# A change to a kernel

A Trainium2 kernel in Tile for eight cores. Each change is traced through the code before it is run; then its result is given, and at the end why.

## The reference

~~~python
import numpy as np
import jax
import jax.numpy as jnp
def _softmax(x, axis=-1):
    return jax.nn.softmax(x, axis=axis)
def _gelu(x):
    return jax.nn.gelu(x, approximate=True)
def _silu(x):
    return jax.nn.silu(x)
def _sigmoid(x):
    return jax.nn.sigmoid(x)
def _layernorm(x, axis=-1, eps=1e-05):
    m = jnp.mean(x, axis=axis, keepdims=True)
    v = jnp.var(x, axis=axis, keepdims=True)
    return (x - m) / jnp.sqrt(v + eps)
def _scatter_add(tgt, idx, src, axis=0):
    return tgt.at[idx].add(src)
def _segment_sum(src, seg, n):
    return jax.ops.segment_sum(src, seg, n)
kernel_name = 'mk_seq_preln_d1_jaxref_r4_d991a8'
def setup_float32(seed: int=0):
    np.random.seed(seed)
    _w = jnp.asarray
    def _L0_attn_setup():
        import jax, jax.numpy as jnp
        import numpy as np
        D_MODEL = 256
        N_HEADS = 16
        D_K = D_MODEL // N_HEADS
        THETA = 10000.0
        def _rope(x, pos):
            half = D_K // 2
            inv_freq = THETA ** (-jnp.arange(0, half, dtype=jnp.float32) * 2.0 / D_K)
            ang = pos[:, None].astype(jnp.float32) * inv_freq[None, :]
            cos, sin = (jnp.cos(ang), jnp.sin(ang))
            x1, x2 = (x[..., 0::2], x[..., 1::2])
            r1 = x1 * cos - x2 * sin
            r2 = x1 * sin + x2 * cos
            out = jnp.stack([r1, r2], axis=-1).reshape(x.shape)
            return out
        key = jax.random.key(0)
        ks = jax.random.split(key, 5)
        b, s = (4, 512)
        sc = 1.0 / np.sqrt(D_MODEL)
        return {'x': jax.random.normal(ks[0], (b, s, D_MODEL), dtype=jnp.float32), 'Wq': jax.random.normal(ks[1], (D_MODEL, D_MODEL), dtype=jnp.float32) * sc, 'Wk': jax.random.normal(ks[2], (D_MODEL, D_MODEL), dtype=jnp.float32) * sc, 'Wv': jax.random.normal(ks[3], (D_MODEL, D_MODEL), dtype=jnp.float32) * sc, 'Wo': jax.random.normal(ks[4], (D_MODEL, D_MODEL), dtype=jnp.float32) * sc}
    _L0_attn_in = _L0_attn_setup()
    def _L0_ffn_setup():
        import jax, jax.numpy as jnp
        import numpy as np
        INT8_MAX = 127.0
        def _absmax_scale(x, axes):
            amax = jnp.max(jnp.abs(x), axis=axes, keepdims=True)
            return jnp.maximum(amax, 1e-12) / INT8_MAX
        key = jax.random.key(0)
        k1, k2 = jax.random.split(key)
        lhs = jax.random.normal(k1, (4, 2048, 256), dtype=jnp.float32)
        rhs = jax.random.normal(k2, (256, 256), dtype=jnp.float32)
        return {'lhs': lhs, 'rhs': rhs}
    _L0_ffn_in = _L0_ffn_setup()
    _d = {'L0_attn_x': _L0_attn_in['x'], 'L0_attn_Wq': _L0_attn_in['Wq'], 'L0_attn_Wk': _L0_attn_in['Wk'], 'L0_attn_Wv': _L0_attn_in['Wv'], 'L0_attn_Wo': _L0_attn_in['Wo'], 'L0_ffn_rhs': _L0_ffn_in['rhs']}
    _x0 = _d['L0_attn_x']
    _d['L0_attn_x'] = jax.random.normal(jax.random.fold_in(jax.random.key(0), 1), (8, 1024, 256), dtype=_x0.dtype)
    del _x0
    return _d
def reference_float32(L0_attn_x, L0_attn_Wq, L0_attn_Wk, L0_attn_Wv, L0_attn_Wo, L0_ffn_rhs):
    def _L0_attn_ref(x, Wq, Wk, Wv, Wo):
        import jax, jax.numpy as jnp
        import numpy as np
        D_MODEL = 256
        N_HEADS = 16
        D_K = D_MODEL // N_HEADS
        THETA = 10000.0
        def _rope(x, pos):
            half = D_K // 2
            inv_freq = THETA ** (-jnp.arange(0, half, dtype=jnp.float32) * 2.0 / D_K)
            ang = pos[:, None].astype(jnp.float32) * inv_freq[None, :]
            cos, sin = (jnp.cos(ang), jnp.sin(ang))
            x1, x2 = (x[..., 0::2], x[..., 1::2])
            r1 = x1 * cos - x2 * sin
            r2 = x1 * sin + x2 * cos
            out = jnp.stack([r1, r2], axis=-1).reshape(x.shape)
            return out
        b, s, _ = x.shape
        pos = jnp.arange(s)
        def split_heads(t):
            return t.reshape(b, s, N_HEADS, D_K).transpose(0, 2, 1, 3).reshape(b * N_HEADS, s, D_K)
        q = split_heads(x @ Wq.T)
        k = split_heads(x @ Wk.T)
        v = split_heads(x @ Wv.T)
        q = _rope(q, pos)
        k = _rope(k, pos)
        score = jnp.einsum('bqd,bkd->bqk', q, k)
        causal = jnp.tril(jnp.ones((s, s), dtype=bool))
        score = jnp.where(causal[None], score, -jnp.inf)
        attn = jax.nn.softmax(score / jnp.sqrt(jnp.float32(D_K)), axis=-1)
        out = jnp.einsum('bqk,bkd->bqd', attn, v)
        out = out.reshape(b, N_HEADS, s, D_K).transpose(0, 2, 1, 3).reshape(b, s, D_MODEL)
        return out @ Wo.T
    def _L0_ffn_ref(lhs, rhs):
        import jax, jax.numpy as jnp
        import numpy as np
        INT8_MAX = 127.0
        def _absmax_scale(x, axes):
            amax = jnp.max(jnp.abs(x), axis=axes, keepdims=True)
            return jnp.maximum(amax, 1e-12) / INT8_MAX
        lhs_scale = _absmax_scale(lhs, (2,))
        rhs_scale = _absmax_scale(rhs, (0,))
        q_lhs = jnp.clip(jnp.round(lhs / lhs_scale), -INT8_MAX, INT8_MAX).astype(jnp.int8)
        q_rhs = jnp.clip(jnp.round(rhs / rhs_scale), -INT8_MAX, INT8_MAX).astype(jnp.int8)
        acc = jax.lax.dot_general(q_lhs, q_rhs, (((2,), (0,)), ((), ())), preferred_element_type=jnp.int32)
        return acc.astype(jnp.float32) * lhs_scale * rhs_scale
    x = L0_attn_x
    x = x + _L0_attn_ref(_layernorm(x, axis=-1), L0_attn_Wq, L0_attn_Wk, L0_attn_Wv, L0_attn_Wo)
    x = x + _L0_ffn_ref(_layernorm(x, axis=-1), L0_ffn_rhs)
    return x
_drawn_inputs = setup_float32
def setup_float32(seed=0):
    import zlib
    import numpy as np
    out = dict(_drawn_inputs(seed))
    spreads = {}
    factors = {}
    for name, (base, spread) in spreads.items():
        noise = np.random.default_rng([zlib.crc32(name.encode()), seed]).standard_normal(out[name].shape)
        drawn = base * np.exp(spread * noise) if base else spread * noise
        out[name] = jnp.asarray(drawn.astype(out[name].dtype))
    for name, factor in factors.items():
        out[name] = (out[name] * factor).astype(out[name].dtype)
    return out
def setup_inputs():
    return {k: jnp.asarray(v).astype(jnp.bfloat16) for k, v in setup_float32(0).items()}
def reference(**inputs):
    out = reference_float32(**{k: v.astype(jnp.float32) for k, v in inputs.items()})
    return jax.tree.map(lambda v: v.astype(jnp.bfloat16), out)
~~~

## The kernel

This version passes the check below. Lines that stand in the diff are not repeated here, as marked.

~~~python
import ml_dtypes
import numpy as np
import concourse.bass as bass
from concourse import mybir
from concourse.libnrt import PhysicalAddress, get_dma_mask_from_physical, logical_to_physical_core_id
BF = mybir.dt.bfloat16
F32 = mybir.dt.float32
ACTF = mybir.ActivationFunctionType
ALU = mybir.AluOpType
AX = mybir.AxisListType
ENG = mybir.EngineType
S = 1024
D = 256
H = 16
DK = 16
MAGIC = 12582912.0
def input_shard_spec():
    return {"L0_attn_x": (("core_a", "core_b", "hbm"), None, None)}
def _consts():
    sel = np.zeros((128, 256), np.float32)
    for h in range(8):
        for r in range(16):
            col = (h // 4) * 128 + 32 * (h % 4) + r
            sel[16 * h + r, col] = 1.0
            if r % 2 == 0:
                sel[16 * h + r + 1, col + 16] = -1.0
            else:
                sel[16 * h + r - 1, col + 16] = 1.0
    mdup = np.zeros((128, 128), np.float32)
    for i in range(4):
        for r in range(16):
            for a in (0, 16):
                for b in (0, 16):
                    mdup[32 * i + a + r, 32 * i + b + r] = 1.0
    ident = np.eye(128, dtype=np.float32)
    half = DK // 2
    inv = (10000.0 ** (-np.arange(half, dtype=np.float32) * np.float32(2.0) / np.float32(DK))).astype(np.float32)
    ang = np.arange(S, dtype=np.float32)[:, None] * inv[None, :]
    cos, sin = np.cos(ang), np.sin(ang)
    tab = np.zeros((128, S), np.float32)
    for i in range(4):
        for r in range(16):
            tab[32 * i + r] = cos[:, r // 2]
            tab[32 * i + 16 + r] = sin[:, r // 2]
    c1 = np.concatenate([sel, mdup, ident], 1).astype(ml_dtypes.bfloat16)
    return c1, tab.astype(ml_dtypes.bfloat16)
def kernel(tc, ins, outs):
    nc = tc.nc
    x = ins["L0_attn_x"]
    out = outs[0]
    c1_np, tab_np = _consts()
    c1_d = nc.inline_tensor(c1_np, name="c1const")
    tab_d = nc.inline_tensor(tab_np, name="ropetab")
    from contextlib import ExitStack
# ... lines 55 to 90 stand in the diff
            for hf in range(2):
# ... lines 92 to 101 stand in the diff
                for rt in range(2):
# ... lines 103 to 151 stand in the diff
            ps = psM.tile([128, 2, 2, 128], BF, name="ps", tag="M")
            for ct in range(2):
                for dt in range(2):
                    nc.tensor.transpose(ps[:, ct, dt, :], rhs[:, dt, ct * 128:(ct + 1) * 128], ident)
            rt = T([128, 2, 256], F32, "rhsT")
            nc.vector.tensor_copy(out=rt[:], in_=ps[:].rearrange("p a b c -> p a (b c)"))
            am = T([128, 2], F32, "rham")
            nc.vector.tensor_reduce(out=am[:], in_=rt[:], axis=AX.X, op=ALU.max, apply_absolute_value=True)
            sc = T([128, 2], F32, "rhsc")
            nc.vector.tensor_scalar(out=sc[:], in0=am[:], scalar1=1e-12, scalar2=1.0 / 127.0, op0=ALU.max, op1=ALU.mult)
            inv = T([128, 2], F32, "rhinv")
            nc.vector.reciprocal(out=inv[:], in_=sc[:])
            qt = T([128, 2, 256], F32, "rhq")
            qb = T([128, 2, 256], BF, "rhqb")
# ... lines 166 to 286 stand in the diff
                node = arm.node_id_4
                phys0 = logical_to_physical_core_id(base, node)
                if r:
                    pa = PhysicalAddress.from_phys(phys0, node_id=node)
                    cc.remote_dma(land[c][:, r, :, :], obs[c][:], remote_sem=cc.sems[c], pid=pa.pnc, routing_id=pa.rid, dma_engine_mask=get_dma_mask_from_physical(arm.pa.phys, phys0))
                else:
                    if c == 0:
# ... lines 294 to 317 stand in the diff
~~~

## The check

Each version is built for the chip and then run in the instruction-level simulator with its race detector on. The run must end, and the outputs must be finite and agree with the reference within bounds. A version can fail by a data race, a semaphore race, a deadlock, NaN or inf, wrong values, a read of memory that it has not written, or a refusal by the build. The simulator fills memory that was never written with NaN and refuses most reads of bytes that still belong to an earlier tile. Tile gives a tile its slot at its first write; tiles of one tag take their slots in the order in which the code first writes them, while other ready work may be reordered; a deadlock over slots is found when the kernel is built. The race detector takes semaphore waits and drains, with what follows from them, as order. Queue order serves between TensorE's matmuls and transposes, except in the row-tile case below; on another engine it does not order a compute instruction's write after an earlier compute instruction's read, whatever the distance. It also counts as data races, when nothing orders them, two engines on one PSUM bank and 32-partition quadrant, reads included; two matmuls from different row tiles of one tiling mode into one bank and quadrant; and two Pool instructions in which different Q7 cores both read or both write the same 16 partitions, the cores being counted from each operand's start partition. A wait on an engine's compute instruction covers its earlier compute instructions. Most reads of SBUF or PSUM bytes last written under another tensor's name are refused, padding included.

## Change 1, to the kernel above

~~~diff
--- before.py
+++ after.py
@@ -55,36 +55,50 @@
     with ExitStack() as st:
         cp = st.enter_context(tc.sbuf_pool(name="consts", bufs=1))
         wk = st.enter_context(tc.sbuf_pool(name="work", bufs=2))
-        pp = st.enter_context(tc.sbuf_pool(name="probs", bufs=6))
+        pp = st.enter_context(tc.sbuf_pool(name="probs", bufs=10))
         psS = st.enter_context(tc.psum_pool(name="psS", bufs=3))
         psA = st.enter_context(tc.psum_pool(name="psA", bufs=1))
         psM = st.enter_context(tc.psum_pool(name="psM", bufs=1))
         dp = st.enter_context(tc.tile_pool(name="dram", bufs=1, space=bass.MemoryType.DRAM))
         def T(shape, dt, name):
             return cp.tile(shape, dt, name=name)
-        xs = [T([128, 4, D], BF, f"x{t}") for t in range(2)]
+        xs = [T([128, 2, D], BF, f"x{t}") for t in range(4)]
         c1 = T([128, 512], BF, "c1")
         tab = T([128, S], BF, "tab")
+        rhs = T([128, 2, D], BF, "rhs")
+        W = {n: T([128, 2, D], BF, n) for n in ("Wq", "Wk", "Wv", "Wo")}
         xf = x[:, :, :].flatten_outer_dims()
-        for t in range(2):
-            nc.sync.dma_start(out=xs[t][:], in_=xf[t * 512:(t + 1) * 512, :].rearrange("(t p) d -> p t d", p=128))
-            if t == 0:
-                nc.sync.dma_start(out=c1[:], in_=c1_d[:, :])
-        W = {}
-        for n in ("Wq", "Wk", "Wv", "Wo"):
-            W[n] = T([128, 2, D], BF, n)
-            nc.scalar.dma_start(out=W[n][:], in_=ins["L0_attn_" + n][:, :].rearrange("(t p) d -> p t d", p=128))
-        nc.sync.dma_start(out=tab[:], in_=tab_d[:, :])
-        rhs = T([128, 2, D], BF, "rhs")
-        nc.sync.dma_start(out=rhs[:], in_=ins["L0_ffn_rhs"][:, :].rearrange("(t p) d -> p t d", p=128))
+        def loadx(eng, t):
+            eng.dma_start(out=xs[t][:], in_=xf[t * 256:(t + 1) * 256, :].rearrange("(t p) d -> p t d", p=128))
+        def loadw(eng, dst, src):
+            eng.dma_start(out=dst[:], in_=src[:, :].rearrange("(t p) d -> p t d", p=128))
+        loadx(nc.sync, 0)
+        loadw(nc.scalar, W["Wq"], ins["L0_attn_Wq"])
+        nc.sync.dma_start(out=c1[:], in_=c1_d[:, :])
+        loadw(nc.scalar, W["Wk"], ins["L0_attn_Wk"])
+        nc.sync.dma_start(out=tab[:, 0:512], in_=tab_d[:, 0:512])
+        loadx(nc.sync, 1)
+        loadw(nc.sync, W["Wv"], ins["L0_attn_Wv"])
+        nc.sync.dma_start(out=tab[:, 512:], in_=tab_d[:, 512:])
+        loadx(nc.sync, 2)
+        loadx(nc.sync, 3)
+        loadw(nc.sync, W["Wo"], ins["L0_attn_Wo"])
+        loadw(nc.sync, rhs, ins["L0_ffn_rhs"])
         sel = c1[:, 0:256]
         mdup = c1[:, 256:384]
         ident = c1[:, 384:512]
+        warm = T([128, 512], BF, "warm")
+        nc.vector.memset(warm[:], 0.0)
         mhalf = T([128, 4], F32, "mhalf")
         nc.gpsimd.memset(mhalf[:], -0.5)
-        vaug = [T([128, 4, H, 32], BF, f"vaug{t}") for t in range(2)]
-        for t in range(2):
+        actw = T([128, 1], BF, "actw")
+        nc.scalar.activation(out=actw[:], in_=warm[:, 0:1], func=ACTF.Exp)
+        vaug = [T([128, 2, H, 32], BF, f"vaug{t}") for t in range(4)]
+        for t in range(4):
             nc.gpsimd.memset(vaug[t][:, :, :, 16:32], 1.0)
+        wps = psM.tile([128, 512], F32, name="wps", tag="M")
+        for _ in range(8):
+            nc.tensor.matmul(wps[:], lhsT=warm[:, 0:128], rhs=warm[:], start=True, stop=True)
         wT = {}
         for n in ("Wq", "Wk"):
             ps = psS.tile([128, 2, 512], F32, name="ps", tag="S")
@@ -92,10 +106,7 @@
                 for rt in range(2):
                     nc.tensor.matmul(ps[:, hf, rt * 256:(rt + 1) * 256], lhsT=W[n][:, rt, hf * 128:(hf + 1) * 128], rhs=sel, start=True, stop=True)
             wT[n] = T([128, 2, 512], BF, n + "T")
-            if n == "Wq":
-                nc.scalar.copy(out=wT[n][:], in_=ps[:])
-            else:
-                nc.vector.tensor_copy(out=wT[n][:], in_=ps[:])
+            nc.scalar.copy(out=wT[n][:], in_=ps[:])
         def prep_plain(n):
             ps = psM.tile([128, 2, 2, 128], BF, name="ps", tag="M")
             for hf in range(2):
@@ -103,49 +114,56 @@
                     nc.tensor.transpose(ps[:, hf, rt, :], W[n][:, rt, hf * 128:(hf + 1) * 128], ident)
             wT[n] = T([128, 2, 256], BF, n + "T")
             nc.vector.tensor_copy(out=wT[n][:], in_=ps[:].rearrange("p a b c -> p a (b c)"))
-        qe = [[T([128, 2, 512], BF, f"qe{g}{t}") for t in range(2)] for g in range(4)]
-        ks = [[T([128, 512], BF, f"ks{g}{t}") for t in range(2)] for g in range(4)]
-        xTs = [T([128, 2, 512], BF, f"xT{t}") for t in range(2)]
-        def prologue(th):
-            stats = wk.tile([128, 4, 6], F32, name="stats", tag="pst")
-            mv = wk.tile([128, 4, 2], F32, name="mv", tag="pmv")
-            rstd = wk.tile([128, 4], F32, name="rstd", tag="prs")
-            xh = wk.tile([128, 4, D], BF, name="xh", tag="pxh")
-            for t in range(4):
-                nc.vector.bn_stats(out=stats[:, t, :], in_=xs[th][:, t, :])
+        qe = [[T([128, 2, 256], BF, f"qe{g}{t}") for t in range(4)] for g in range(4)]
+        ks = [[T([128, 256], BF, f"ks{g}{t}") for t in range(4)] for g in range(4)]
+        xTs = [T([128, 2, 256], BF, f"xT{t}") for t in range(4)]
+        def prologue(c):
+            early = c < 2
+            stats = wk.tile([128, 2, 6], F32, name="stats", tag="pst")
+            mv = wk.tile([128, 2, 2], F32, name="mv", tag="pmv")
+            rstd = wk.tile([128, 2], F32, name="rstd", tag="prs")
+            xh = wk.tile([128, 2, D], BF, name="xh", tag="pxh")
+            for t in range(2):
+                nc.vector.bn_stats(out=stats[:, t, :], in_=xs[c][:, t, :])
                 nc.vector.bn_aggr(out=mv[:, t, :], in_=stats[:, t, :])
-            ve = wk.tile([128, 4], F32, name="ve", tag="pve")
+            ve = wk.tile([128, 2], F32, name="ve", tag="pve")
             nc.vector.tensor_scalar(out=ve[:], in0=mv[:, :, 1], scalar1=1e-5, scalar2=None, op0=ALU.add)
-            nc.gpsimd.tensor_tensor(out=rstd[:], in0=ve[:], in1=mhalf[:], op=ALU.pow)
-            for t in range(4):
-                nc.vector.tensor_scalar(out=xh[:, t, :], in0=xs[th][:, t, :], scalar1=mv[:, t, 0:1], scalar2=rstd[:, t:t + 1], op0=ALU.subtract, op1=ALU.mult)
-            pt = psM.tile([128, 2, 512], BF, name="pt", tag="M")
-            for t in range(4):
+            nc.gpsimd.tensor_tensor(out=rstd[:], in0=ve[:], in1=mhalf[:, 0:2], op=ALU.pow)
+            for t in range(2):
+                nc.vector.tensor_scalar(out=xh[:, t, :], in0=xs[c][:, t, :], scalar1=mv[:, t, 0:1], scalar2=rstd[:, t:t + 1], op0=ALU.subtract, op1=ALU.mult)
+            yield
+            xT = xTs[c]
+            pt = psM.tile([128, 2, 256], BF, name="pt", tag="M")
+            for t in range(2):
                 for hf in range(2):
                     nc.tensor.transpose(pt[:, hf, t * 128:(t + 1) * 128], xh[:, t, hf * 128:(hf + 1) * 128], ident)
-            xT = xTs[th]
-            (nc.scalar.copy if th == 0 else nc.vector.tensor_copy)(out=xT[:], in_=pt[:])
+            (nc.scalar.copy if c == 0 else nc.vector.tensor_copy)(out=xT[:], in_=pt[:])
+            yield
+            tb = tab[:, c * 256:(c + 1) * 256].unsqueeze(1).to_broadcast([128, 2, 256])
             for g in range(4):
-                ps = psS.tile([128, 2, 512], F32, name="ps", tag="S")
+                if early:
+                    ps = psS.tile([128, 2, 512], F32, name="ps", tag="S")[:, 0, :].rearrange("p (a q) -> p a q", a=2)
+                else:
+                    ps = psM.tile([128, 2, 256], F32, name="ps", tag="M")[:]
                 for a, n in enumerate(("Wq", "Wk")):
                     for hf in range(2):
                         nc.tensor.matmul(ps[:, a, :], lhsT=wT[n][:, hf, g * 128:(g + 1) * 128], rhs=xT[:, hf, :], start=hf == 0, stop=hf == 1)
-                tb = tab[:, th * 512:(th + 1) * 512].unsqueeze(1).to_broadcast([128, 2, 512])
-                nc.vector.tensor_tensor(out=qe[g][th][:], in0=ps[:], in1=tb, op=ALU.mult)
-                kp = psM.tile([128, 512], F32, name="kp", tag="M")
-                nc.tensor.matmul(kp[:], lhsT=mdup, rhs=qe[g][th][:, 1, :], start=True, stop=True)
-                if th == 0:
-                    nc.scalar.copy(out=ks[g][th][:], in_=kp[:])
-                else:
-                    nc.vector.tensor_copy(out=ks[g][th][:], in_=kp[:])
+                nc.vector.tensor_tensor(out=qe[g][c][:], in0=ps, in1=tb, op=ALU.mult)
+                yield
+                kp = psM.tile([128, 256], F32, name="kp", tag="M")
+                nc.tensor.matmul(kp[:], lhsT=mdup, rhs=qe[g][c][:, 1, :], start=True, stop=True)
+                (nc.scalar.copy if c == 0 else nc.vector.tensor_copy)(out=ks[g][c][:], in_=kp[:])
+                yield
                 if g == 0:
-                    if th == 0:
-                        prep_plain("Wv")
-                    ps = psS.tile([128, 2, 512], F32, name="ps", tag="S")
-                    for tt in range(4):
+                    if early:
+                        ps = psS.tile([128, 2, 512], F32, name="ps", tag="S")[:, 0, :].rearrange("p (a q) -> p a q", a=2)
+                    else:
+                        ps = psM.tile([128, 2, 256], F32, name="ps", tag="M")[:]
+                    for tt in range(2):
                         for hf in range(2):
-                            nc.tensor.matmul(ps[:, tt // 2, (tt % 2) * 256:(tt % 2 + 1) * 256], lhsT=xT[:, hf, tt * 128:(tt + 1) * 128], rhs=wT["Wv"][:, hf, :], start=hf == 0, stop=hf == 1)
-                    nc.vector.tensor_copy(out=vaug[th][:, :, :, 0:16], in_=ps[:].rearrange("p a (b h d) -> p (a b) h d", b=2, h=H))
+                            nc.tensor.matmul(ps[:, tt, :], lhsT=xT[:, hf, tt * 128:(tt + 1) * 128], rhs=wT["Wv"][:, hf, :], start=hf == 0, stop=hf == 1)
+                    nc.vector.tensor_copy(out=vaug[c][:, :, :, 0:16], in_=ps.rearrange("p b (h d) -> p b h d", h=H))
+                    yield
         qrhs = T([128, 2, D], BF, "qrhs")
         rsc = T([128, D], F32, "rsc")
         def prep_ffn():
@@ -166,121 +184,162 @@
             for ct in range(2):
                 nc.vector.tensor_scalar(out=qt[:, ct, :], in0=rt[:, ct, :], scalar1=inv[:, ct:ct + 1], scalar2=MAGIC, op0=ALU.mult, op1=ALU.add)
             nc.vector.tensor_scalar(out=qb[:], in0=qt[:], scalar1=MAGIC, scalar2=None, op0=ALU.subtract)
-            nc.vector.tensor_scalar(out=qb[:], in0=qb[:], scalar1=127.0, scalar2=-127.0, op0=ALU.min, op1=ALU.max)
-            ps2 = psM.tile([128, 2, 2, 128], BF, name="ps2", tag="M")
-            for ct in range(2):
-                for dt in range(2):
-                    nc.tensor.transpose(ps2[:, dt, ct, :], qb[:, ct, dt * 128:(dt + 1) * 128], ident)
-            nc.vector.tensor_copy(out=qrhs[:], in_=ps2[:].rearrange("p a b c -> p a (b c)"))
             sc2 = T([128, 2], F32, "rhsc2")
             nc.vector.tensor_scalar(out=sc2[:], in0=sc[:], scalar1=1.0 / 127.0, scalar2=None, op0=ALU.mult)
             scd = dp.tile([2, 128], F32, name="scd")
             nc.sync.dma_start(out=scd[:, :].rearrange("t p -> p t"), in_=sc2[:])
             nc.sync.dma_start(out=rsc[:], in_=scd[:, :].flatten().partition_broadcast(128))
-        accT = [[T([128, 256], BF, f"accT{b}{g}") for g in range(4)] for b in range(2)]
-        def attention(c):
-            th, qo = c // 2, (c % 2) * 256
+            yield
+            ps2 = psM.tile([128, 2, 2, 128], BF, name="ps2", tag="M")
+            for ct in range(2):
+                for dt in range(2):
+                    nc.tensor.transpose(ps2[:, dt, ct, :], qb[:, ct, dt * 128:(dt + 1) * 128], ident)
+            nc.vector.tensor_scalar(out=qrhs[:], in0=ps2[:].rearrange("p a b c -> p a (b c)"), scalar1=127.0, scalar2=-127.0, op0=ALU.min, op1=ALU.max)
+            yield
+        CH = [[0, 1], [2, 3], [4, 5], [6], [7]]
+        accT = [[T([128, 128 * len(q)], BF, f"accT{c}{g}") for g in range(4)] for c, q in enumerate(CH)]
+        def unit_list(c):
+            q = CH[c]
+            nq = 128 * len(q)
+            units, cur, off = [], [], 0
+            for kt in range(q[-1] + 1):
+                lo = 128 if (len(q) == 2 and kt == q[1]) else 0
+                if off + nq - lo > 512:
+                    units.append(cur)
+                    cur, off = [], 0
+                cur.append((kt, lo, nq - lo, off))
+                off += nq - lo
+            units.append(cur)
+            return units
+        class Step:
+            pass
+        steps = []
+        for c in range(len(CH)):
+            ul = unit_list(c)
             for g in range(4):
-                acc = psA.tile([128, 256], F32, name="acc", tag="A")
-                for pr in range(2):
-                    for j in range(c + 1):
-                        diag = j == c
-                        sp = psS.tile([128, 2, 512], F32, name="sp", tag="S")
-                        pt = pp.tile([128, 2, 512], BF, name="pt", tag="P")
-                        for b in range(2):
-                            kt = 2 * j + b
-                            for hh in range(2):
-                                i = pr * 2 + hh
-                                lo = 128 if diag and b else 0
-                                n = 256 - lo
-                                nc.tensor.matmul(
-                                    sp[:, hh, b * 256:b * 256 + n],
-                                    lhsT=ks[g][kt // 4][32 * i:32 * i + 32, (kt % 4) * 128:(kt % 4 + 1) * 128],
-                                    rhs=qe[g][th][32 * i:32 * i + 32, 0, qo + lo:qo + 256],
-                                    start=True, stop=True)
-                        w = 384 if diag else 512
-                        nc.scalar.activation(out=pt[:, :, 0:w], in_=sp[:, :, 0:w], func=ACTF.Exp, scale=0.25)
-                        if diag:
-                            pv = pt[:].rearrange("p h (b q) -> p h b q", b=2)[:, :, :, 0:128]
-                            nc.gpsimd.affine_select(out=pv, in_=pv, pattern=[[0, 2], [0, 2], [1, 128]], compare_op=ALU.is_ge, fill=0.0, base=0, channel_multiplier=-1)
-                        for b in range(2):
-                            kt = 2 * j + b
-                            for hh in range(2):
-                                i = pr * 2 + hh
-                                h = g * 4 + i
-                                lo = 128 if diag and b else 0
-                                n = 256 - lo
-                                nc.tensor.matmul(
-                                    acc[32 * i:32 * i + 32, lo:256],
-                                    lhsT=vaug[kt // 4][:, kt % 4, h, :],
-                                    rhs=pt[:, hh, b * 256:b * 256 + n],
-                                    start=(j == 0 and b == 0), stop=(diag and b == 1))
-                nc.vector.tensor_copy(out=accT[c % 2][g][:], in_=acc[:])
-        obs = [T([128, 2, D], BF, f"ob{c}") for c in range(4)]
+                for k, u in enumerate(ul):
+                    s = Step()
+                    s.c, s.g, s.u, s.first, s.last, s.pts = c, g, u, k == 0, k == len(ul) - 1, [None, None]
+                    steps.append(s)
+        def qap(g, i, q0, n):
+            t, o = q0 // 256, q0 % 256
+            return qe[g][t][32 * i:32 * i + 32, 0, o:o + n]
+        def QK(s, pr):
+            sp = psS.tile([128, 2, 512], F32, name="sp", tag="S")
+            pt = pp.tile([128, 2, 512], BF, name="pt", tag="P")
+            s.pts[pr] = pt
+            q = CH[s.c]
+            for kt, lo, n, off in s.u:
+                for hh in range(2):
+                    i = pr * 2 + hh
+                    nc.tensor.matmul(
+                        sp[:, hh, off:off + n],
+                        lhsT=ks[s.g][kt // 2][32 * i:32 * i + 32, (kt % 2) * 128:(kt % 2 + 1) * 128],
+                        rhs=qap(s.g, i, q[0] * 128 + lo, n),
+                        start=True, stop=True)
+            w = s.u[-1][3] + s.u[-1][2]
+            nc.scalar.activation(out=pt[:, :, 0:w], in_=sp[:, :, 0:w], func=ACTF.Exp, scale=0.25)
+            if s.last:
+                if len(q) == 2:
+                    pv = pt[:].rearrange("p h (b q) -> p h b q", b=2)[:, :, :, 0:128]
+                    pat = [[0, 2], [0, 2], [1, 128]]
+                else:
+                    o = s.u[-1][3]
+                    pv = pt[:, :, o:o + 128]
+                    pat = [[0, 2], [1, 128]]
+                nc.gpsimd.affine_select(out=pv, in_=pv, pattern=pat, compare_op=ALU.is_ge, fill=0.0, base=0, channel_multiplier=-1)
+        accs = {}
+        def PV(s):
+            nq = 128 * len(CH[s.c])
+            if s.first:
+                accs[s.g] = psA.tile([128, 256], F32, name="acc", tag="A")
+            acc = accs[s.g]
+            for k, (kt, lo, n, off) in enumerate(s.u):
+                for i in range(4):
+                    nc.tensor.matmul(
+                        acc[32 * i:32 * i + 32, lo:lo + n],
+                        lhsT=vaug[kt // 2][:, kt % 2, s.g * 4 + i, :],
+                        rhs=s.pts[i // 2][:, i % 2, off:off + n],
+                        start=(s.first and k == 0), stop=(s.last and k == len(s.u) - 1))
+            if s.last:
+                nc.vector.tensor_copy(out=accT[s.c][s.g][:], in_=acc[:, 0:nq])
+        obs = [T([128, len(q), D], BF, f"ob{c}") for c, q in enumerate(CH)]
         def post(c):
-            at = psM.tile([128, 2, 512], BF, name="at", tag="M")
-            for t in range(2):
+            nt = len(CH[c])
+            W2 = 128 * nt
+            at = psM.tile([128, nt, 512], BF, name="at", tag="M")
+            for t in range(nt):
                 for g in range(4):
-                    nc.tensor.transpose(at[:, t, g * 128:(g + 1) * 128], accT[c % 2][g][:, t * 128:(t + 1) * 128], ident)
+                    nc.tensor.transpose(at[:, t, g * 128:(g + 1) * 128], accT[c][g][:, t * 128:(t + 1) * 128], ident)
             av = at[:].rearrange("p t (h e) -> p (t h) e", e=32)
-            rec = wk.tile([128, 32, 1], F32, name="rec", tag="rec")
+            rec = wk.tile([128, 16 * nt, 1], F32, name="rec", tag="rec")
             nc.vector.reciprocal(out=rec[:], in_=av[:, :, 16:17])
-            o = wk.tile([128, 32, 16], BF, name="o", tag="o")
-            nc.vector.tensor_tensor(out=o[:], in0=av[:, :, 0:16], in1=rec[:].to_broadcast([128, 32, 16]), op=ALU.mult)
-            ov = o[:].rearrange("p (t a h) e -> p t a (h e)", t=2, a=2)
-            ot = psM.tile([128, 2, 256], BF, name="ot", tag="M")
-            for t in range(2):
+            o = wk.tile([128, 16 * nt, 16], BF, name="o", tag="o")
+            nc.vector.tensor_tensor(out=o[:], in0=av[:, :, 0:16], in1=rec[:].to_broadcast([128, 16 * nt, 16]), op=ALU.mult)
+            yield
+            ov = o[:].rearrange("p (t a h) e -> p t a (h e)", t=nt, a=2)
+            ot = psM.tile([128, 2, W2], BF, name="ot", tag="M")
+            for t in range(nt):
                 for a in range(2):
                     nc.tensor.transpose(ot[:, a, t * 128:(t + 1) * 128], ov[:, t, a, :], ident)
-            oT = wk.tile([128, 2, 256], BF, name="oT", tag="oT")
+            oT = wk.tile([128, 2, W2], BF, name="oT", tag="oT")
             nc.vector.tensor_copy(out=oT[:], in_=ot[:])
-            y = psM.tile([128, 2, D], F32, name="y", tag="M")
-            for t in range(2):
+            yield
+            y = psM.tile([128, nt, D], F32, name="y", tag="M")
+            for t in range(nt):
                 for a in range(2):
                     nc.tensor.matmul(y[:, t, :], lhsT=oT[:, a, t * 128:(t + 1) * 128], rhs=wT["Wo"][:, a, :], start=a == 0, stop=a == 1)
-            x1 = wk.tile([128, 2, D], F32, name="x1", tag="x1")
-            nc.vector.tensor_tensor(out=x1[:], in0=y[:], in1=xs[c // 2][:, (c % 2) * 2:(c % 2) * 2 + 2, :], op=ALU.add)
-            st6 = wk.tile([128, 2, 6], F32, name="st6", tag="st6")
-            mv = wk.tile([128, 2, 2], F32, name="mv2", tag="mv2")
-            for t in range(2):
+            x1 = wk.tile([128, nt, D], F32, name="x1", tag="x1")
+            q0 = CH[c][0]
+            nc.vector.tensor_tensor(out=x1[:], in0=y[:], in1=xs[q0 // 2][:, q0 % 2:q0 % 2 + nt, :], op=ALU.add)
+            st6 = wk.tile([128, nt, 6], F32, name="st6", tag="st6")
+            mv = wk.tile([128, nt, 2], F32, name="mv2", tag="mv2")
+            for t in range(nt):
                 nc.vector.bn_stats(out=st6[:, t, :], in_=x1[:, t, :])
                 nc.vector.bn_aggr(out=mv[:, t, :], in_=st6[:, t, :])
-            ve = wk.tile([128, 2], F32, name="ve2", tag="ve2")
-            rstd = wk.tile([128, 2], F32, name="rstd2", tag="rstd2")
+            ve = wk.tile([128, nt], F32, name="ve2", tag="ve2")
+            rstd = wk.tile([128, nt], F32, name="rstd2", tag="rstd2")
             nc.vector.tensor_scalar(out=ve[:], in0=mv[:, :, 1], scalar1=1e-5, scalar2=None, op0=ALU.add)
-            nc.gpsimd.tensor_tensor(out=rstd[:], in0=ve[:], in1=mhalf[:, 0:2], op=ALU.pow)
-            d = wk.tile([128, 2, D], F32, name="d", tag="d")
-            for t in range(2):
+            nc.gpsimd.tensor_tensor(out=rstd[:], in0=ve[:], in1=mhalf[:, 0:nt], op=ALU.pow)
+            d = wk.tile([128, nt, D], F32, name="d", tag="d")
+            for t in range(nt):
                 nc.vector.tensor_scalar(out=d[:, t, :], in0=x1[:, t, :], scalar1=mv[:, t, 0:1], scalar2=None, op0=ALU.subtract)
-            am = wk.tile([128, 2], F32, name="am", tag="am")
+            am = wk.tile([128, nt], F32, name="am", tag="am")
             nc.vector.tensor_reduce(out=am[:], in_=d[:], axis=AX.X, op=ALU.max, apply_absolute_value=True)
-            aml = wk.tile([128, 2], F32, name="aml", tag="aml")
+            aml = wk.tile([128, nt], F32, name="aml", tag="aml")
             nc.vector.tensor_tensor(out=aml[:], in0=am[:], in1=rstd[:], op=ALU.mult)
             nc.vector.tensor_scalar(out=aml[:], in0=aml[:], scalar1=1e-12, scalar2=None, op0=ALU.max)
-            qs = wk.tile([128, 2], F32, name="qs", tag="qs")
+            qs = wk.tile([128, nt], F32, name="qs", tag="qs")
             nc.vector.reciprocal(out=qs[:], in_=aml[:])
             nc.vector.scalar_tensor_tensor(out=qs[:], in0=qs[:], scalar=127.0, in1=rstd[:], op0=ALU.mult, op1=ALU.mult)
-            qf = wk.tile([128, 2, D], F32, name="qf", tag="qf")
-            qb = wk.tile([128, 2, D], BF, name="qb", tag="qb")
-            for t in range(2):
+            qf = wk.tile([128, nt, D], F32, name="qf", tag="qf")
+            qb = wk.tile([128, nt, D], BF, name="qb", tag="qb")
+            for t in range(nt):
                 nc.vector.tensor_scalar(out=qf[:, t, :], in0=d[:, t, :], scalar1=qs[:, t:t + 1], scalar2=MAGIC, op0=ALU.mult, op1=ALU.add)
             nc.vector.tensor_scalar(out=qb[:], in0=qf[:], scalar1=MAGIC, scalar2=None, op0=ALU.subtract)
-            qt = psM.tile([128, 2, 256], BF, name="qt", tag="M")
-            for t in range(2):
+            yield
+            yield
+            yield
+            qt = psM.tile([128, 2, W2], BF, name="qt", tag="M")
+            for t in range(nt):
                 for a in range(2):
                     nc.tensor.transpose(qt[:, a, t * 128:(t + 1) * 128], qb[:, t, a * 128:(a + 1) * 128], ident)
-            qT = wk.tile([128, 2, 256], BF, name="qT", tag="qT")
+            qT = wk.tile([128, 2, W2], BF, name="qT", tag="qT")
             nc.vector.tensor_scalar(out=qT[:], in0=qt[:], scalar1=127.0, scalar2=-127.0, op0=ALU.min, op1=ALU.max)
-            f = psM.tile([128, 2, D], F32, name="f", tag="M")
-            for t in range(2):
+            yield
+            f = psM.tile([128, nt, D], F32, name="f", tag="M")
+            for t in range(nt):
                 for a in range(2):
                     nc.tensor.matmul(f[:, t, :], lhsT=qT[:, a, t * 128:(t + 1) * 128], rhs=qrhs[:, a, :], start=a == 0, stop=a == 1)
-            fs = wk.tile([128, 2, D], F32, name="fs", tag="fs")
-            for t in range(2):
+            fs = wk.tile([128, nt, D], F32, name="fs", tag="fs")
+            for t in range(nt):
                 nc.vector.scalar_tensor_tensor(out=fs[:, t, :], in0=f[:, t, :], scalar=aml[:, t:t + 1], in1=rsc[:], op0=ALU.mult, op1=ALU.mult)
             nc.vector.tensor_tensor(out=obs[c][:], in0=fs[:], in1=x1[:], op=ALU.add)
-        land = [T([128, 8, 2, D], BF, f"land{c}") for c in range(4)]
+            yield
+        land = [T([128, 8, len(q), D], BF, f"land{c}") for c, q in enumerate(CH)]
         def send(cc, c):
+            nt = len(CH[c])
+            q0 = CH[c][0]
             for arm in tc.SwitchCoreId([ENG.Pool, ENG.SP], n=256):
                 r = arm.logical % 8
                 base = arm.logical - r
@@ -294,24 +353,76 @@
                         cc.wait_entry_barrier(synchronizes=[land[0][:]])
                     n = sum(bin(get_dma_mask_from_physical(logical_to_physical_core_id(base + q, node), phys0)).count("1") for q in range(1, 8))
                     cc.wait_inc(cc.sems[c], n, acquire=[land[c][:]])
-                    nc.sync.dma_start(out=out[0, c * 256:(c + 1) * 256, :].rearrange("(t p) d -> p t d", p=128), in_=obs[c][:])
-                    for t in range(2):
-                        lo = c * 256 + t * 128
+                    nc.sync.dma_start(out=out[0, q0 * 128:(q0 + nt) * 128, :].rearrange("(t p) d -> p t d", p=128), in_=obs[c][:])
+                    for t in range(nt):
+                        lo = (q0 + t) * 128
                         nc.sync.dma_start(out=out[1:8, lo:lo + 128, :].rearrange("r p d -> p r d"), in_=land[c][:, 1:8, t, :])
-        prologue(0)
-        attention(0)
-        prologue(1)
-        prep_plain("Wo")
-        prep_ffn()
-        with tc.collective(replica_groups=[list(range(8))], shared_outs=[l[:] for l in land], sems=4) as cc:
-            attention(1)
-            post(0)
-            send(cc, 0)
-            attention(2)
-            post(1)
-            send(cc, 1)
-            attention(3)
-            post(2)
-            send(cc, 2)
-            post(3)
-            send(cc, 3)
+            yield
+        def wo_prep():
+            prep_plain("Wo")
+            yield
+        def wv_prep():
+            prep_plain("Wv")
+            yield
+        def chain(*gs):
+            for g in gs:
+                yield from g
+        def zipped(a, b):
+            a, b = iter(a), iter(b)
+            done = [False, False]
+            while not all(done):
+                for k, it in enumerate((a, b)):
+                    if not done[k]:
+                        try:
+                            next(it)
+                            yield
+                        except StopIteration:
+                            done[k] = True
+        LAG = 2
+        with tc.collective(replica_groups=[list(range(8))], shared_outs=[l[:] for l in land], sems=len(CH)) as cc, \
+                tc.manual_schedule(engines={ENG.PE, ENG.Activation, ENG.Pool}):
+            p0, p1 = prologue(0), prologue(1)
+            def adv(g, n=1):
+                for _ in range(n):
+                    next(g, None)
+            adv(p0)
+            prep_plain("Wv")
+            adv(p0)
+            adv(p1)
+            adv(p0, 2)
+            pend = []
+            idx = 0
+            def run_step(extras, per):
+                nonlocal idx
+                s = steps[idx]
+                QK(s, 0)
+                adv(extras, per[0])
+                QK(s, 1)
+                pend.append(s)
+                if len(pend) > LAG:
+                    PV(pend.pop(0))
+                adv(extras, per[1])
+                idx += 1
+            run_step(p0, (1, 2))
+            run_step(p0, (0, 2))
+            adv(p1, 1)
+            run_step(p0, (0, 2))
+            run_step(p1, (1, 3))
+            ex = chain(p1, prologue(2))
+            for _ in range(8):
+                run_step(ex, (1, 2))
+            adv(ex, 100)
+            ex = chain(zipped(chain(wo_prep(), prep_ffn(), post(0)), prologue(3)), send(cc, 0), post(1))
+            for _ in range(12):
+                run_step(ex, (1, 1))
+            ex2 = chain(ex, send(cc, 1), post(2), send(cc, 2))
+            for _ in range(8):
+                run_step(ex2, (1, 1))
+            ex3 = chain(ex2, post(3), send(cc, 3))
+            for _ in range(8):
+                run_step(ex3, (1, 1))
+            while pend:
+                PV(pend.pop(0))
+            adv(ex3, 100)
+            adv(post(4), 100)
+            adv(send(cc, 4), 100)
~~~

### Trace

1. The diff, hunk by hunk.
 - Pools and loads: `probs` goes from 6 to 10 bufs. `xs` becomes four [128,2,256] tiles, the DMAs are reordered and `tab` is loaded in halves. `warm`, `actw`, `wps` are new, and `vaug` becomes four tiles.
 - Weight prep: both `wT` copies go to ScalarE.
 - Prologue: it becomes a generator over four chunks of 256 rows. Chunks 0 and 1 take `ps` from tag S, chunks 2 and 3 from tag M.
 - `prep_ffn`: it becomes a generator, and the clip moves onto the PSUM evacuation into `qrhs`.
 - Attention: `attention` becomes `unit_list`, `steps`, `QK`, `PV`. `accT` is now per chunk `CH = [[0, 1], [2, 3], [4, 5], [6], [7]]`.
 - `post`, `send`: generators with `nt` tiles; five `land` tiles and five semaphores.
 - Driver: `manual_schedule` on PE, Activation and Pool, with `run_step`, `LAG = 2`, `chain`, `zipped`, `adv`.

2. PSUM space. A tag S tile is 2×512 fp32 = 4 KiB, two banks, times 3 = 6. Tags A and M take one bank each: 8 of 8. The widest M tile is 2 KiB (`at` with nt=2: 2×512 bf16; `y`: 2×256 fp32). It fits.

3. Can tag M with one buffer deadlock across interleaved generators? A tile held over a `yield` could do it. `pt`, `ps`, `kp`, `ps2`, `at`, `ot`, `y`, `qt`, `f` are each written and last read between two yields. `wps` has only TensorE writers and no reader. No M tile is held across a switch.

4. Row tiles. In `QK`, `sp[:, hh, off:off + n]` gives head i = pr*2+hh its own bank; several kt in one bank share row tile i. In `PV` four heads write four quadrants of one bank with K=128. The Trainium skill's PSUM page makes quadrants independent for collisions and for `first_mm` clearing. `start` is set only on the first matmul of each quadrant, which covers all nq columns since lo=0 there. Sound.

5. Units. c=0: (0,0,256,0),(1,128,128,256), one unit. c=1: two units; c=2: three. c=3: kt 0–3, then kt 4–6, two units. c=4: two. Times four groups: 4+8+12+8+8 = 40 steps, and `run_step` is called 4+8+12+8+8 = 40 times. The mask for c=3 starts at o=256 and for c=4 at 384, each the diagonal block. For pairs, blocks 0 and 256 are the diagonals. Indices agree.

6. `pt` slots: at step s, steps s-2, s-1 and s are live, 6 tiles of 10. `PV(s-2)` runs inside step s, after `QK(s,1)`. That timing matters for every reader of `accT`.

7. Does the code write `qe`, `ks`, `vaug` before reading them? `prologue` has 11 yields: xh, xT, then qe0, ks0, vaug, qe1, ks1, qe2, ks2, qe3, ks3. Before step 0, p0 stands at yield 4 (ks0). Step 0 moves it to 7, step 1 to 9, step 2 to 11, so groups 1, 2, 3 are ready for steps 1, 2, 3. `PV(0)` comes in step 2, after vaug[0]. p1 is at yield 6 after step 3; step 4 reads qe[0][1], step 5 reads ks[0][1]. Step 4 brings p1 to 9, step 5 finishes it, and step 6 is covered. Steps 4 to 11 give `ex` 24 advances for p1's 5 yields left and the 11 of prologue 2, which completes prologue 2 before step 12. These reads are all preceded by their writes.

8. Now `post` against `accT`. `PV` writes `accT[s.c][s.g]` only when `s.last`. Is each chunk's group 3 finished before `post(c)` starts? Yields are needed: `wo_prep` 1, `prep_ffn` 2 (after the `rsc` DMA and after `qrhs`), `post` 7 (o; oT; three in a row; qT; obs), `send` 1.
 - `zipped`: 1+2+7 = 10 on one side, 11 on the other, 21 advances; a `StopIteration` consumes none.
 - post(0) starts after `PV(3)`, which ran in step 5. Fine.
 - Then send(0) is advance 22, post(1) is 23–29. Steps 12–23 give 24 advances, so two of post(1) are done. `PV(11)` ran in step 13. Fine.

9. Steps 24–31 give advances 25–40. post(1) ends at 29, send(1) is 30, post(2) is 31–37, send(2) is 38. Advance 31 falls in step 27; `PV(23)` ran in step 25. post(2) is fine. Advances 39 and 40, in step 31, find `ex2` empty and `next(g, None)` does nothing.

10. `ex3 = chain(ex2, post(3), send(cc, 3))` is first advanced in step 32, at `adv(extras, per[0])`, right after `QK(s, 0)`. That starts post(3), whose first lines transpose `accT[c][g]` for g = 0..3. Chunk 3 occupies steps 24–31, group 3 being steps 30 and 31. At this point `pend` is [30, 31]: step 31 popped step 29, so groups 0–2 are written. `PV(30)` comes later in step 32, and `PV(31)`, with `s.last`, in step 33. Thus `nc.tensor.transpose(at[:, 0, 384:512], accT[3][3][:, 0:128], ident)` is issued before `nc.vector.tensor_copy(out=accT[s.c][s.g][:], ...)` for (3,3), its sole writer.

11. Could something close this? `accT[3][3]` is a tile of its own in a one-buffer pool, written nowhere else. Tile derives dependencies from the order of the code, so the later copy becomes a write after the read, not its source. Reordering cannot help, and PE is held to written order. The count would need five more yields to move post(3) behind `PV(31)`; all yield lines are printed. post(4) comes after `pend` is drained, so only chunk 3 is hit.

12. Remaining places. `mhalf[:, 0:nt]` is in bounds. The clip reading bf16 PSUM and writing SBUF on VectorE is legal. `land` indices match `nt`. The details of `cc` are not traced here.

13. Weighing: the read of `accT[3][3]` before its first write holds on every schedule. The tile has no written bytes, nor even a slot, at that read, so the forecast is an unwritten read. A build that stops on the unslotted tile (as a cycle or a refusal), or NaN carried through `at`, is the lesser alternative.

Verdict before the run: it reads memory that it has not written, or goes out of bounds (chance of passing: 4 in 100).

### Result

The version produced NaN or inf.

~~~text
concourse.bass_interp.WorkerFailure: Worker process crashed during simulation: 1 (exit code 1), 4 (exit code 1), 8 (exit code 1)
Worker 1 raised bass_rust.NonfiniteError: at_2677 has 512 nan elements, 25%
(The other workers' errors are in this exception's `raised`, and on stderr.)
~~~

## Trying a fix

Step 10 found it: post(3) starts in step 32, before PV(31). The 512 NaN are 128 partitions times the four heads of group 3, 25% of the 128 × 16 denominators av[:, :, 16:17] of at_2677. Holding post(3) back until PV(31) is traced closes it.

~~~diff
--- before.py
+++ after.py
@@ -420,6 +420,6 @@
                 run_step(ex2, (1, 1))
             ex3 = chain(ex2, post(3), send(cc, 3))
-            for _ in range(8):
-                run_step(ex3, (1, 1))
+            for k in range(8):
+                run_step(ex2 if k < LAG else ex3, (1, 1))
             while pend:
                 PV(pend.pop(0))
~~~

Steps 32 and 33 now advance only ex2, exhausted after 38 advances. PV(31) and its copy into accT[3][3] come in step 33, so post(3) starts in step 34 behind all four writers. Steps 34 to 39 give 12 advances for its 7 yields and the one of send(cc, 3). No tile or buffer is added. The risk is a race or numerical fault that the NaN hid, notably in chunk 4 or the sends. Chance of passing: 87 in 100.

The patched version passed the check.

The run confirms the cause, and the check found no second fault behind the NaN; the patched version was not run on a chip. The patch cures the fault: `post(3)` is entered in step 34, after the copy written in step 33. It gives up the interleaving of `post(3)` with steps 32 and 33, and keeps the rest of the change. By the counts the other chunks need no mending, though the order of chunks 0 to 2 still rests on counted yields.

## Why change 1 failed

The deciding rule is in how Tile reads the code: it orders accesses as written, so a later write cannot feed an earlier read. Before the change, plain calls kept the order: `attention(3)` wrote its copies into `accT` before `post(3)` was called. On a chip (not run) the early transpose would take whatever bytes SBUF held, so heads 12 to 15 of query tile 6 would be wrong; this is harm and more than a checker's objection.

The trace in hindsight. The forecast's cause is the real one, but the reported symptom differs. Steps 8 to 11 decided it: the 38 yields, `pend` as [30, 31], `PV(31)` in step 33 and "five more yields" all recount correctly against the printed lines.

Step 13 is right that the bytes read were never written, but wrong to expect a refusal of the read and to make NaN "the lesser alternative": the program was built and ran, and the message refuses no read but reports NaN in `at`. Its "nor even a slot" rests on the check's rule that a slot comes at the first write; that rule did not stop the early read from being built and run.

Step 12 left the `cc` details untraced, and the failing run does not settle them. The patched version keeps the `cc` lines and passes.

To carry over. When generators are interleaved by counted yields with a lagged producer, count the advances, swallowed ones included, to the first read of each tile and compare them with the step that writes it, chunk by chunk.
